# Separate short opening stages to fill the software pipeline, with the first normalise-and-transpose stage moved one tile ahead

A Trainium2 kernel in raw Bass, reviewed for correctness before it was run.

## The reference

~~~python
import numpy as np
import jax
import jax.numpy as jnp
def _softmax(x, axis=-1):
    return jax.nn.softmax(x, axis=axis)
def _gelu(x):
    return jax.nn.gelu(x, approximate=True)
def _silu(x):
    return jax.nn.silu(x)
def _sigmoid(x):
    return jax.nn.sigmoid(x)
def _layernorm(x, axis=-1, eps=1e-05):
    m = jnp.mean(x, axis=axis, keepdims=True)
    v = jnp.var(x, axis=axis, keepdims=True)
    return (x - m) / jnp.sqrt(v + eps)
def _scatter_add(tgt, idx, src, axis=0):
    return tgt.at[idx].add(src)
def _segment_sum(src, seg, n):
    return jax.ops.segment_sum(src, seg, n)
kernel_name = 'mk_seq_preln_d1_jaxref_r8_078685'
def setup_inputs(seed: int=0):
    np.random.seed(seed)
    _w = jnp.asarray
    def _L0_attn_setup():
        import jax, jax.numpy as jnp
        import numpy as np
        E = 128
        H = 16
        D = E // H
        WIN = 32
        STRIDE = 128
        G = 1
        B = 2
        L = 4097
        key = jax.random.key(seed)
        ks = jax.random.split(key, 9)
        s = 0.02
        return {'hidden_states': jax.random.normal(ks[0], (B, L, E), jnp.float32), 'Wq': jax.random.normal(ks[1], (E, E), jnp.float32) * s, 'bq': jnp.zeros((E,), jnp.float32), 'Wk': jax.random.normal(ks[2], (E, E), jnp.float32) * s, 'bk': jnp.zeros((E,), jnp.float32), 'Wv': jax.random.normal(ks[3], (E, E), jnp.float32) * s, 'bv': jnp.zeros((E,), jnp.float32), 'Wo': jax.random.normal(ks[4], (E, E), jnp.float32) * s, 'bo': jnp.zeros((E,), jnp.float32)}
    _L0_attn_in = _L0_attn_setup()
    def _L0_ffn_setup():
        import jax, jax.numpy as jnp
        import numpy as np
        NUM_EXPERTS = 8
        TOP_K = 2
        key = jax.random.key(seed)
        ks = jax.random.split(key, 5)
        B, L, E, H, N = (2, 256, 128, 256, NUM_EXPERTS)
        return {'x': jax.random.normal(ks[0], (B, L, E), dtype=jnp.float32), 'gate_kernel': jax.random.normal(ks[1], (E, N), dtype=jnp.float32) / np.sqrt(E), 'w0_kernel': jax.random.normal(ks[2], (N, E, H), dtype=jnp.float32) / np.sqrt(E), 'w1_kernel': jax.random.normal(ks[3], (N, E, H), dtype=jnp.float32) / np.sqrt(E), 'wo_kernel': jax.random.normal(ks[4], (N, H, E), dtype=jnp.float32) / np.sqrt(H)}
    _L0_ffn_in = _L0_ffn_setup()
    _d = {'L0_attn_hidden_states': _L0_attn_in['hidden_states'], 'L0_attn_Wq': _L0_attn_in['Wq'], 'L0_attn_bq': _L0_attn_in['bq'], 'L0_attn_Wk': _L0_attn_in['Wk'], 'L0_attn_bk': _L0_attn_in['bk'], 'L0_attn_Wv': _L0_attn_in['Wv'], 'L0_attn_bv': _L0_attn_in['bv'], 'L0_attn_Wo': _L0_attn_in['Wo'], 'L0_attn_bo': _L0_attn_in['bo'], 'L0_ffn_gate_kernel': _L0_ffn_in['gate_kernel'], 'L0_ffn_w0_kernel': _L0_ffn_in['w0_kernel'], 'L0_ffn_w1_kernel': _L0_ffn_in['w1_kernel'], 'L0_ffn_wo_kernel': _L0_ffn_in['wo_kernel']}
    _x0 = _d['L0_attn_hidden_states']
    _d['L0_attn_hidden_states'] = jax.random.normal(jax.random.fold_in(jax.random.key(seed), 1), (32, 256, 128), dtype=_x0.dtype)
    del _x0
    return _d
def reference(L0_attn_hidden_states, L0_attn_Wq, L0_attn_bq, L0_attn_Wk, L0_attn_bk, L0_attn_Wv, L0_attn_bv, L0_attn_Wo, L0_attn_bo, L0_ffn_gate_kernel, L0_ffn_w0_kernel, L0_ffn_w1_kernel, L0_ffn_wo_kernel):
    def _L0_attn_ref(hidden_states, Wq, bq, Wk, bk, Wv, bv, Wo, bo):
        import jax, jax.numpy as jnp
        import numpy as np
        E = 128
        H = 16
        D = E // H
        WIN = 32
        STRIDE = 128
        G = 1
        B = 2
        L = 4097
        b, seq_len, e = hidden_states.shape
        scale = 1.0 / jnp.sqrt(jnp.asarray(D, hidden_states.dtype))
        q = (hidden_states @ Wq + bq).reshape(b, seq_len, H, D)
        k = (hidden_states @ Wk + bk).reshape(b, seq_len, H, D)
        v = (hidden_states @ Wv + bv).reshape(b, seq_len, H, D)
        qg = q[:, :G]
        gw = jnp.einsum('bghd,bshd->bhgs', qg, k) * scale
        gp = jax.nn.softmax(gw, axis=-1)
        gctx = jnp.einsum('bhgs,bshd->bghd', gp, v).reshape(b, G, e)
        ql, kl, vl = (q[:, G:], k[:, G:], v[:, G:])
        Lc = seq_len - G
        num_windows = max(1, (Lc - WIN) // STRIDE + 1)
        starts = jnp.arange(num_windows) * STRIDE
        widx = starts[:, None] + jnp.arange(WIN)
        qw = ql[:, widx]
        kw = kl[:, widx]
        vw = vl[:, widx]
        aw = jnp.einsum('bwqhd,bwkhd->bwhqk', qw, kw) * scale
        ap = jax.nn.softmax(aw, axis=-1)
        ctx = jnp.einsum('bwhqk,bwkhd->bwqhd', ap, vw)
        ctx = ctx.reshape(b, num_windows * WIN, e)
        flat = widx.reshape(-1)
        local = jnp.zeros((b, Lc, e), hidden_states.dtype).at[:, flat].add(ctx)
        counts = jnp.zeros((Lc,), hidden_states.dtype).at[flat].add(1.0)
        counts = jnp.maximum(counts, 1.0)
        local = local / counts[None, :, None]
        out = jnp.concatenate([gctx, local], axis=1)
        return out @ Wo + bo
    def _L0_ffn_ref(x, gate_kernel, w0_kernel, w1_kernel, wo_kernel):
        import jax, jax.numpy as jnp
        import numpy as np
        NUM_EXPERTS = 8
        TOP_K = 2
        B, L, E = x.shape
        gate_logits = jnp.einsum('ble,en->bln', x, gate_kernel)
        top_k_weights, top_k_indices = jax.lax.top_k(gate_logits, TOP_K)
        softmax_probs = jax.nn.softmax(top_k_weights.astype(jnp.float32), axis=-1)
        weights = jnp.zeros_like(gate_logits)
        b_idx = jnp.arange(B)[:, None, None]
        l_idx = jnp.arange(L)[:, None]
        weights = weights.at[b_idx, l_idx, top_k_indices].set(softmax_probs)
        layer_w0 = jnp.einsum('ble,neh->blnh', x, w0_kernel)
        layer_w1 = jnp.einsum('ble,neh->blnh', x, w1_kernel)
        layer_mult = jax.nn.silu(layer_w0) * layer_w1
        intermediate = jnp.einsum('blnh,nhe->blne', layer_mult, wo_kernel)
        output = jnp.einsum('blne,bln->ble', intermediate, weights)
        return output
    x = L0_attn_hidden_states
    x = x + _L0_attn_ref(_layernorm(x, axis=-1), L0_attn_Wq, L0_attn_bq, L0_attn_Wk, L0_attn_bk, L0_attn_Wv, L0_attn_bv, L0_attn_Wo, L0_attn_bo)
    x = x + _L0_ffn_ref(_layernorm(x, axis=-1), L0_ffn_gate_kernel, L0_ffn_w0_kernel, L0_ffn_w1_kernel, L0_ffn_wo_kernel)
    return x
_drawn_inputs = setup_inputs
def setup_inputs(seed=0):
    import zlib
    import numpy as np
    out = dict(_drawn_inputs(seed))
    spreads = {'L0_attn_bq': (0.0, 0.8),
     'L0_attn_bk': (0.0, 0.8),
     'L0_attn_bv': (0.0, 0.317),
     'L0_attn_bo': (0.0, 0.1)}
    factors = {'L0_attn_Wq': 8.0, 'L0_attn_Wk': 8.0, 'L0_attn_Wv': 3.586}
    for name, (base, spread) in spreads.items():
        noise = np.random.default_rng([zlib.crc32(name.encode()), seed]).standard_normal(out[name].shape)
        drawn = base * np.exp(spread * noise) if base else spread * noise
        out[name] = jnp.asarray(drawn.astype(out[name].dtype))
    for name, factor in factors.items():
        out[name] = (out[name] * factor).astype(out[name].dtype)
    return out
~~~

## The kernel before

This version passed the check below.

Parts that the change does not touch are left out, as marked.

~~~python
import concourse.bass as bass
from concourse import mybir
from contextlib import ExitStack
def preln_attention_moe_kernel(
    nc: bass.Bass,
    x: bass.AP,
    wq: bass.AP,
    bq: bass.AP,
    wk: bass.AP,
    bk: bass.AP,
    wv: bass.AP,
    bv: bass.AP,
    wo: bass.AP,
    bo: bass.AP,
    gate: bass.AP,
    w0: bass.AP,
    w1: bass.AP,
    w2: bass.AP,
    out: bass.AP,
):
    fp32 = mybir.dt.float32
    fp32r = mybir.dt.float32r
    u32 = mybir.dt.uint32
    ALU = mybir.AluOpType
    ACT = mybir.ActivationFunctionType
    AX = mybir.AxisListType
    NSEQ, SEQ, E = x.shape
    NE, _, H = w0.shape
    HEADS, D, WIN = 16, 8, 32
    SCALE = float(D) ** -0.5
    EPS = 1e-5
    P = 128
    NB = 4
    TOK = NB * P
    NT = NSEQ * SEQ // TOK
    NS = TOK // SEQ
    HC = H // P
    K = NE * HC
    LEAD = 4
    LAG = 2
    HG = HEADS // 4
    QC = WIN + 1
    GR = 32
    NH = 4
    NQ = 4
    NW = 3 * NE
    x_v = x.rearrange("s l e -> (s l) e").rearrange("(t j p) e -> t p j e", j=NB, p=P)
    out_v = out.rearrange("s l e -> (s l) e").rearrange("(t j p) e -> t p j e", j=NB, p=P)
    w_rows = nc.dram_tensor("routing_rows", (NT, NE * TOK), fp32).ap()
    ctx = ExitStack()
    with ctx:
        def sb(name, shape, dt=fp32):
            return ctx.enter_context(nc.sbuf_tensor(name, shape, dt))
        def pb(name, shape, dt=fp32):
            return ctx.enter_context(nc.psum_tensor(name, shape, dt))
        def sem(name):
            return ctx.enter_context(nc.semaphore(name))
# ... lines 58 to 73 left out
        X = sb("X", [P, NT * TOK])
# ... lines 75 to 83 left out
        QT, KT = sb("QT", [P, NB, QC]), sb("KT", [P, NB, WIN])
# ... lines 85 to 97 left out
        C = sb("C", [P, NB, QC])
# ... lines 99 to 113 left out
        AB = pb("AB", [P, 2, 2, TOK])
        YB = pb("YB", [P, TOK])
# ... lines 116 to 142 left out
                             "h_hi_ready", "h_lo_ready", "Y_done"))
        yT_ready, OT_done, y_ready = sem("yT_ready"), sem("OT_done"), sem("y_ready")
        stored = [sem("stored0"), sem("stored1")]
        def need(eng, s, n):
            if not (isinstance(n, int) and n <= 0):
                eng.wait_ge(s, n)
        def tile_of(X_, a, rows=P):
            return X_[0:rows, bass.ds(a * TOK, TOK)]
        def has(a):
            return not isinstance(a, int) or 0 <= a < NT
        def most(a):
            return min(a, NT) if isinstance(a, int) else a
        def splitting(t, k):
            return isinstance(t, int) and 0 <= (t + 2) * K + k < NW
        def over_tiles(eng, macro):
            for t in range(-3, 1):
                macro(t, t % 2)
            with eng.Fori(0, (NT - 4) // 2, 1) as i:
                macro(i * 2 + 1, 1)
                macro(i * 2 + 2, 0)
            for t in range(NT - 3, NT):
                macro(t, t % 2)
        block = ctx.enter_context(nc.Block())
        @block.sync
        def _(sp):
            def load_x(a, u):
                need(sp, x_in[u], (a - u) // 2 * 16 if isinstance(a, int) else (a - u) * 8)
                sp.dma_start(tile_of(X, a).rearrange("p (j e) -> p j e", j=NB),
                             x_v[bass.ds(a, 1)].rearrange("a p j e -> (a p) j e")
                             if not isinstance(a, int) else x_v[a]).then_inc(x_in[u], 16)
            load_x(0, 0)
            for dst, src in ((Wq, wq), (Wk, wk), (Wv, wv), (Wo, wo), (G_in, gate)):
                sp.dma_start(dst[:], src).then_inc(small_in, 16)
            for dst, src in ((Bq, bq), (Bk, bk), (Bv, bv)):
                sp.dma_start(dst[:], src.rearrange("(p o) -> p o", o=1)).then_inc(small_in, 16)
            sp.dma_start(Bo[:], bo.rearrange("(o e) -> o e", o=1).broadcast_to([P, E])).then_inc(small_in, 16)
            load_x(1, 1)
            with sp.Fori(1, NT // 2, 1) as i:
                load_x(i * 2, 0)
                load_x(i * 2 + 1, 1)
            def spread_routing(a, u):
                if isinstance(a, int) and a == 1:
                    sp.wait_ge(w_lo_ready, NW + 1)
                sp.wait_ge(w_tile_ready, a + 1)
                sp.dma_start(w_rows[bass.ds(a, 1)].rearrange("o (r p) -> (o r) p", p=P), w_tile[:]).then_inc(rows_out, 16)
                sp.wait_ge(rows_out, a * 16 + 16)
                part = NE * TOK // NQ
                for q in range(NQ):
                    sp.dma_start(Wb[:, u, q * part:(q + 1) * part],
                                 w_rows[bass.ds(a, 1), q * part:(q + 1) * part].broadcast_to([P, part])).then_inc(wb_in[q], 16)
            def store(t, u):
                sp.wait_ge(y_ready, t + 1)
                dst = out_v[t] if isinstance(t, int) else out_v[bass.ds(t, 1)].rearrange("a p j e -> (a p) j e")
                sp.dma_start(dst, y_out[:, u]).then_inc(stored[u], 16)
            def macro(t, u):
                if has(t - 1):
                    store(t - 1, 1 - u)
                if has(t + 1):
                    spread_routing(t + 1, 1 - u)
            over_tiles(sp, macro)
            store(NT - 1, (NT - 1) % 2)
            for u in range(2):
                sp.wait_ge(stored[u], NT // 2 * 16)
        @block.gpsimd
        def _(pool):
            g = nc.gpsimd
            g.memset(ident[:], 0.0)
            g.memset(head_mask[:], 1.0)
            g.memset(group_mask[:], 1.0)
            g.memset(half_power[:], -0.5)
            g.memset(eps[:], EPS)
            g.memset(C[:], 0.0)
            for n in range(NE):
                g.memset(expert_no[:, n:n + 1], float(n))
            pool.drain()
            g.affine_select(out=ident[:], in_=ident[:], compare_op=ALU.not_equal, fill=1.0, base=0,
                            pattern=[[-1, P]], channel_multiplier=1).then_inc(ident_ready, 1)
# ... lines 220 to 243 left out
            def norm_scale(a, stats_ready, mv, var, rstd, mr, shift, used, ready):
                pool.wait_ge(stats_ready, a + 1)
                need(pool, used, a)
                g.tensor_tensor(var[:], mv[:, :, 1], eps[:], ALU.add)
# ... lines 248 to 252 left out
                g.tensor_scalar(shift[:], mr[:], -1.0, None, ALU.mult).then_inc(ready, 1)
            def scale1(a):
                norm_scale(a, stats1_ready, mv1, var1, rstd1, mr1, shift1, xn1_ready, scale1_ready)
            def scale2(a):
                norm_scale(a, stats2_ready, mv2, var2, rstd2, mr2, shift2, xn2_ready, scale2_ready)
            def spread_q_glob(a):
                pool.wait_ge(QT_ready, a + 1)
                need(pool, U_done, a)
                g.tensor_tensor(q_glob[:], QT[:, 0:NB:2, 0:1].broadcast_to([P, NS, GR]),
                                head_mask[:].unsqueeze(1).broadcast_to([P, NS, GR]), ALU.mult).then_inc(q_glob_ready, 1)
            def spread_q(a):
                need(pool, S_done, a)
                g.tensor_tensor(q_heads[:], QT[:, :, 1:QC].unsqueeze(2).broadcast_to([P, NB, 4, WIN]),
                                in_group[:].unsqueeze(1).unsqueeze(3).broadcast_to([P, NB, 4, WIN]), ALU.mult)
            def spread_k(a):
                pool.wait_ge(KT_ready, a + 1)
                g.tensor_tensor(k_groups[:], KT[:].unsqueeze(2).broadcast_to([P, NB, HG, WIN]),
                                group_rows[:].unsqueeze(1).unsqueeze(3).broadcast_to([P, NB, HG, WIN]),
                                ALU.mult).then_inc(qk_spread, 1)
            def add_bo(a):
                pool.wait_ge(xn1_ready, a + 1)
                xt = tile_of(X, a).rearrange("p (j e) -> p j e", j=NB)
                g.tensor_tensor(xt, xt, Bo[:].unsqueeze(1).broadcast_to([P, NB, E]), ALU.add).then_inc(bo_added, 1)
            def window_probs(a):
                pool.wait_ge(wrec_ready, a + 1)
                need(pool, wpT_ready, a)
                g.tensor_tensor(wpn[:].rearrange("p (b k) -> p b k", k=WIN), wp[:].rearrange("p (b k) -> p b k", k=WIN),
                                wrec[:].unsqueeze(2).broadcast_to([P, HG * NB, WIN]), ALU.mult).then_inc(wpn_ready, 1)
            def token_weights(a):
                pool.wait_ge(share_ready, a + 1)
                need(pool, WT_done, a)
                g.tensor_tensor(picked[:], pick[:], share[:].unsqueeze(2).broadcast_to([P, 2, NE, NB]), ALU.mult)
                pool.drain()
                g.tensor_tensor(W_tok[:], picked[:, 0], picked[:, 1], ALU.add).then_inc(W_tok_ready, 1)
            def weight(t, u, k):
                if k % (K // NQ) == 0:
                    pool.wait_ge(wb_in[k // (K // NQ)], t * 16 + 16)
                pool.wait_ge(prod_ready, t * K + k + 1)
                n = k // HC
                h = hid[:, k % NH]
                g.tensor_tensor(h, h, Wb[:, u, n * TOK:(n + 1) * TOK], ALU.mult).then_inc(hid_ready, 1)
            def macro(t, u):
                for k in range(K):
                    if has(t):
                        weight(t, u, k)
                    if k == 6 and has(t + 3):
                        scale1(t + 3)
                    if k == 4 and has(t + 2):
                        window_probs(t + 2)
                    if k == 8 and has(t + 2):
                        add_bo(t + 2)
                    if k == 11 and has(t + 3):
                        spread_q_glob(t + 3)
                    if k == 11 and has(t + 1):
                        token_weights(t + 1)
                    if k == 12 and has(t + 3):
                        spread_q(t + 3)
                    if k == 13 and has(t + 3):
                        spread_k(t + 3)
                    if k == 14 and has(t + 2):
                        scale2(t + 2)
            pool.wait_ge(small_in, 9 * 16)
            over_tiles(pool, macro)
        @block.scalar
        def _(act):
            s = nc.scalar
            def normalise1(a, u, j):
                if j == 0:
                    act.wait_ge(scale1_ready, a + 1)
                    need(act, mix_done, a - 1)
                    s.activation(idle[:, 0:1], rstd1[:, 0:1], ACT.Copy)
                ins = s.activation(xn1[:, u, j], X[:, bass.ds(a * TOK + j * E, E)], ACT.Identity,
                                   scale=rstd1[:, j:j + 1], bias=shift1[:, j:j + 1])
                if j == NB - 1:
                    ins.then_inc(xn1_ready, 1)
            def keep_xT(a):
                act.wait_ge(T1_done, a + 1)
                need(act, G_done, a)
                s.activation(xT[:], P0[:], ACT.Identity)
                win = P0[:].rearrange("p (j q) -> p j q", q=P)[:, :, 1:QC]
                s.activation(xT_win[:], win.unsqueeze(2).broadcast_to([P, NB, 4, WIN]), ACT.Identity).then_inc(xT_ready, 1)
            def keep_qk(a):
                act.wait_ge(QK_done, a + 1)
                need(act, qk_spread, a)
# ... lines 337 to 339 left out
                s.activation(KT[:], P0[:, nq:nq + NB * WIN].rearrange("p (j q) -> p j q", q=WIN), ACT.Identity,
                             bias=Bk[:, 0:1]).then_inc(KT_ready, 1)
            def keep_U(a):
                act.wait_ge(U_done, a + 1)
                need(act, sg_ready, a)
                s.activation(c_glob[:], P1[0:NS * GR, NS * GR:NS * GR + 1], ACT.Identity)
                s.activation(U[:], P1[:, 0:NS * GR], ACT.Identity).then_inc(U_ready, 1)
            def exps(a):
                act.wait_ge(sg_ready, a + 1)
                need(act, pgn_ready, a)
# ... lines 350 to 353 left out
                s.activation(wp[:], ws[:], ACT.Exp, scale=SCALE).then_inc(wp_ready, 1)
            def keep_context(a):
                act.wait_ge(CT_done, a + 1)
                need(act, O_done, a)
                s.activation(C[:, :, 1:QC], P1[:, 0:NB * WIN].rearrange("p (j q) -> p j q", q=WIN), ACT.Identity,
                             bias=Bv[:, 0:1]).then_inc(C_ready, 1)
            def split_x(a, u):
                act.wait_ge(T2_done, a + 1)
                need(act, B_done, a * K - K)
                s.activation(x_hi[:, u], P0[:], ACT.Copy).then_inc(x_hi_ready, 1)
            def keep_logits(a):
                act.wait_ge(logits_done, a + 1)
                need(act, share_ready, a)
                s.activation(lg[:], P0[:, 0:NB * NE].rearrange("p (j n) -> p j n", n=NE), ACT.Copy).then_inc(lg_ready, 1)
            def tanh(a):
                act.wait_ge(gap_ready, a + 1)
                s.activation(tanh_gap[:], gap[:], ACT.Tanh, scale=0.5).then_inc(tanh_ready, 1)
            def keep_w_tile(a):
                act.wait_ge(WT_done, a + 1)
                need(act, rows_out, a * 16)
                s.activation(w_tile[:], P2[0:NE * NB, 0:P], ACT.Copy).then_inc(w_tile_ready, 1)
            def silu(t, k):
                act.wait_ge(A_done, t * K + k + 1)
                need(act, prod_ready, t * K + k - 1)
                s.activation(sil[:, k % 2], AB[:, k % 2, 0], ACT.Silu).then_inc(sil_ready, 1)
            def split_h(t, k):
                act.wait_ge(hid_ready, t * K + k + 1)
                need(act, Y_done, t * K + k - NH + 1)
                s.activation(h_hi[:, k % NH], hid[:, k % NH], ACT.Copy).then_inc(h_hi_ready, 1)
            def split_weights(i):
                m, sl = i // NE, slice(i % NE * H, (i % NE + 1) * H)
                act.wait_ge(moe_in, 3 * 16)
                s.activation(W_hi[:, m, sl], W_in[m][:, sl], ACT.Copy).then_inc(w_hi_ready, 1)
            def macro(t, u):
                for k in range(K):
                    if has(t):
                        silu(t, k)
                    if k == 3 and has(t + 2):
                        exps(t + 2)
                    if k >= LAG and has(t):
                        split_h(t, k - LAG)
                    if k < LAG and has(t - 1):
                        split_h(t - 1, K + k - LAG)
                    if k in (7, 8) and has(t + 3):
                        for j in range(2 * (k - 7), 2 * (k - 6)):
                            normalise1(t + 3, 1 - u, j)
                    if k == 4 and has(t + 1):
                        split_x(t + 1, 1 - u)
                    if k == 8 and has(t + 1):
                        keep_logits(t + 1)
                    if k == 10 and has(t + 2):
                        keep_context(t + 2)
                    if k == 9 and has(t + 3):
                        keep_xT(t + 3)
                    if k == 11 and has(t + 3):
                        keep_qk(t + 3)
                    if k == 10 and has(t + 1):
                        tanh(t + 1)
                    if k == 14 and has(t + 3):
                        keep_U(t + 3)
                    if k == 14 and has(t + 1):
                        keep_w_tile(t + 1)
                    if splitting(t, k):
                        split_weights((t + 2) * K + k)
            act.wait_ge(small_in, 9 * 16)
            act.wait_ge(consts_ready, 1)
            act.wait_ge(wkT_done, 1)
            s.activation(WkT[:], P0[:, 0:P], ACT.Identity).then_inc(wkT_ready, 1)
            s.activation(G_hi[:], G_in[:], ACT.Copy).then_inc(w_hi_ready, 1)
            act.dma_start(W_in[0].rearrange("p (n h) -> p n h", n=NE), w0.rearrange("n e h -> e n h")).then_inc(moe_in, 16)
            act.dma_start(W_in[1].rearrange("p (n h) -> p n h", n=NE), w1.rearrange("n e h -> e n h")).then_inc(moe_in, 16)
            act.dma_start(W_in[2].rearrange("p (n e) -> p n e", e=E), w2.rearrange("n (c p) e -> p (n c) e", p=P)).then_inc(moe_in, 16)
            over_tiles(act, macro)
            for k in range(K - LAG, K):
                split_h(NT - 1, k)
        @block.vector
        def _(dve):
            v = nc.vector
            def statistics(a, stats, mv, used, ready, spare):
                need(dve, used, a)
                v.memset(idle[:, spare:spare + 1], 0.0)
                for j in range(NB):
                    v.bn_stats(stats[:, j], X[:, bass.ds(a * TOK + j * E, E)])
                dve.drain()
                for j in range(NB):
                    last = v.bn_aggr(mv[:, j], stats[:, j])
                last.then_inc(ready, 1)
            def statistics1(a, u):
                dve.wait_ge(x_in[u], (a - u) // 2 * 16 + 16 if isinstance(a, int) else (a - u) * 8 + 16)
                statistics(a, stats1, mv1, scale1_ready, stats1_ready, 2)
            def statistics2(a):
                dve.wait_ge(x1_ready, a + 1)
                statistics(a, stats2, mv2, scale2_ready, stats2_ready, 3)
            def normalise2(a):
                dve.wait_ge(scale2_ready, a + 1)
                need(dve, T2_done, a)
# ... lines 450 to 453 left out
                last.then_inc(xn2_ready, 1)
            def spread_v(a):
                dve.wait_ge(V_done, a + 1)
                need(dve, CT_done, a)
                v.tensor_tensor(v_heads[:].rearrange("p w (c m) -> p (w c) m", m=4 * D),
                                P1[:].rearrange("p (b m) -> p b m", m=4 * D),
                                group_mask[:].unsqueeze(1).broadcast_to([P, HG * NB, 4 * D]), ALU.mult).then_inc(v_heads_ready, 1)
            def global_scores(a):
                dve.wait_ge(G_done, a + 1)
                dve.wait_ge(U_ready, a + 1)
# ... lines 464 to 468 left out
                v.tensor_scalar(gshift[:], gmax[:], -SCALE, None, ALU.mult).then_inc(sg_ready, 1)
            def window_scores(a):
                dve.wait_ge(S_done, a + 1)
                need(dve, wp_ready, a)
# ... lines 473 to 475 left out
                v.tensor_tensor(ws[:].rearrange("p (b k) -> p b k", k=WIN), sc,
                                wmax[:].unsqueeze(2).broadcast_to([P, HG * NB, WIN]), ALU.subtract).then_inc(ws_ready, 1)
            def global_probs(a):
                dve.wait_ge(pg_ready, a + 1)
                need(dve, pgT_done, a)
                v.reciprocal(grec[:], gsum[:])
                dve.drain()
                v.tensor_scalar(pgn[:], pg[:], grec[:, 0:1], None, ALU.mult).then_inc(pgn_ready, 1)
            def window_sums(a):
                dve.wait_ge(wp_ready, a + 1)
                need(dve, wpn_ready, a)
                v.tensor_reduce(wsum[:], wp[:].rearrange("p (b k) -> p b k", k=WIN), AX.X, ALU.add)
                dve.drain()
                v.reciprocal(wrec[:], wsum[:]).then_inc(wrec_ready, 1)
            def turn_probs(a):
                dve.wait_ge(wpn_ready, a + 1)
                need(dve, CT_done, a)
                v.transpose(wpT[:], wpn[:]).then_inc(wpT_ready, 1)
            def keep_pgT(a):
                dve.wait_ge(pgT_done, a + 1)
                need(dve, mix_done, a)
                v.tensor_copy(pgT[:], P2[:, 0:2 * NS * GR].rearrange("p (c r) -> p c r", c=2)).then_inc(pgT_ready, 1)
            def keep_mix(a):
                dve.wait_ge(mix_done, a + 1)
                need(dve, Z_done, a)
                v.tensor_copy(gmix[:], P2[:, 0:NS * GR]).then_inc(gmix_ready, 1)
            def global_context(a):
                dve.wait_ge(Z_done, a + 1)
                need(dve, O_done, a)
# ... lines 505 to 509 left out
                v.tensor_scalar(C[:, 0:NB:2, 0], zctx[:], Bv[:, 0:1], None, ALU.add).then_inc(zctx_ready, 1)
            def add_attention(a):
                dve.wait_ge(O_done, a + 1)
                dve.wait_ge(bo_added, a + 1)
                xt = tile_of(X, a, QC)
                v.tensor_tensor(xt, xt, P0[0:QC, :], ALU.add).then_inc(x1_ready, 1)
            def rest_x(a, u):
                dve.wait_ge(x_hi_ready, a + 1)
                need(dve, B_done, a * K - K)
                v.tensor_tensor(x_lo[:, u], P0[:], x_hi[:, u], ALU.subtract).then_inc(x_lo_ready, 1)
            def top_two(a):
                dve.wait_ge(lg_ready, a + 1)
                need(dve, W_tok_ready, a)
                v.memset(idle[:, 4:5], 0.0)
                for j in range(NB):
                    v.max(top[:, j], lg[:, j])
                dve.drain()
                v.tensor_tensor(gap[:], top[:, :, 0], top[:, :, 1], ALU.subtract).then_inc(gap_ready, 1)
                for j in range(NB):
                    v.max_index(top_no[:, j], top[:, j], lg[:, j])
# ... lines 530 to 532 left out
                for r in range(2):
                    v.tensor_tensor(pick[:, r], expert_no[:].unsqueeze(2).broadcast_to([P, NE, NB]),
                                    top_nof[:, :, r].unsqueeze(1).broadcast_to([P, NE, NB]), ALU.is_equal)
            def shares(a):
                dve.wait_ge(tanh_ready, a + 1)
                v.tensor_scalar(share[:, 0], tanh_gap[:], 0.5, 0.5, ALU.mult, ALU.add)
# ... lines 539 to 544 left out
            def rest_h(t, k):
                dve.wait_ge(h_hi_ready, t * K + k + 1)
                v.tensor_tensor(h_lo[:, k % NH], hid[:, k % NH], h_hi[:, k % NH], ALU.subtract).then_inc(h_lo_ready, 1)
            def keep_y(t):
                dve.wait_ge(Y_done, t * K + K)
# ... lines 550 to 555 left out
            def macro(t, u):
                for k in range(K):
                    if has(t):
                        product(t, k)
                        if k >= LAG:
                            rest_h(t, k - LAG)
                    if k < LAG and has(t - 1):
                        rest_h(t - 1, K + k - LAG)
                    if k == 0 and has(t + 1):
                        normalise2(t + 1)
                    if k == 1 and has(t + 2):
                        global_scores(t + 2)
                    if k == 2 and has(t - 1):
                        keep_y(t - 1)
                    if k == 5 and has(t + 3):
                        statistics1(t + 3, 1 - u)
                    if k == 3 and has(t + 2):
                        window_sums(t + 2)
                    if k == 4 and has(t + 2):
                        global_probs(t + 2)
                    if k == 4 and has(t + 1):
                        rest_x(t + 1, 1 - u)
                    if k == 6 and has(t + 2):
                        turn_probs(t + 2)
                    if k == 7 and has(t + 2):
                        keep_pgT(t + 2)
                    if k == 7 and has(t - 1):
                        finish(t - 1, 1 - u)
                    if k == 9 and has(t + 2):
                        keep_mix(t + 2)
                    if k == 9 and has(t + 1):
                        top_two(t + 1)
                    if k == 11 and has(t + 1):
                        shares(t + 1)
                    if k == 11 and has(t + 2):
                        global_context(t + 2)
                    if k == 11 and has(t + 3):
                        spread_v(t + 3)
                    if k == 13 and has(t + 2):
                        add_attention(t + 2)
                    if k == 14 and has(t + 2):
                        statistics2(t + 2)
                    if k == 15 and has(t + 3):
                        window_scores(t + 3)
                    if k == K - 1 and isinstance(t, int) and t == -3:
                        dve.wait_ge(w_hi_ready, 1)
                        v.tensor_tensor(G_lo[:], G_in[:], G_hi[:], ALU.subtract).then_inc(w_lo_ready, 1)
                    if splitting(t, k):
                        rest_weights((t + 2) * K + k)
            def rest_weights(i):
                m, sl = i // NE, slice(i % NE * H, (i % NE + 1) * H)
                dve.wait_ge(w_hi_ready, i + 2)
                v.tensor_tensor(W_lo[:, m, sl], W_in[m][:, sl], W_hi[:, m, sl], ALU.subtract).then_inc(w_lo_ready, 1)
            dve.wait_ge(consts_ready, 1)
            over_tiles(dve, macro)
            for k in range(K - LAG, K):
                rest_h(NT - 1, k)
            keep_y(NT - 1)
            finish(NT - 1, (NT - 1) % 2)
        @block.tensor
        def _(pe):
            mm = nc.tensor.matmul
            def turn_x1(a, u):
                pe.wait_ge(xn1_ready, a + 1)
                need(pe, lg_ready, a - 1)
                for j in range(NB):
                    last = nc.tensor.transpose(P0[:, j * P:(j + 1) * P], xn1[:, u, j], ident[:])
                last.then_inc(T1_done, 1)
            def project_qk(a):
                pe.wait_ge(xT_ready, a + 1)
                xw = xT[:].rearrange("p (j q) -> p j q", q=P)
                nq = NB * QC
                mm(P0[:, 0:nq], Wq[:], xw[:, :, 0:QC], start=True, stop=True)
                mm(P0[:, nq:nq + NB * WIN], Wk[:], xw[:, :, 1:QC], start=True, stop=True).then_inc(QK_done, 1)
            def project_v(a):
                pe.wait_ge(xT_ready, a + 1)
                need(pe, C_ready, a)
                for w in range(NB):
                    last = mm(P1[:, w * E:(w + 1) * E], xT_win[:, w].rearrange("p r k -> p (r k)"), Wv[:], start=True, stop=True)
                last.then_inc(V_done, 1)
            def fold_keys(a):
                pe.wait_ge(q_glob_ready, a + 1)
                pe.wait_ge(v_heads_ready, a + 1)
                qg = q_glob[:].rearrange("p s h -> p (s h)")
                mm(P1[:, 0:NS * GR], WkT[:], qg, start=True, stop=True)
                mm(P1[0:NS * GR, NS * GR:NS * GR + 1], qg, Bk[:], start=True, stop=True).then_inc(U_done, 1)
            def score_global(a):
                pe.wait_ge(U_ready, a + 1)
                need(pe, w_tile_ready, a - 1)
# ... lines 645 to 649 left out
                last.then_inc(G_done, 1)
            def score_windows(a):
                pe.wait_ge(qk_spread, a + 1)
                pe.wait_ge(U_ready, a + 1)
# ... lines 654 to 656 left out
                last.then_inc(S_done, 1)
            def turn_global_probs(a):
                pe.wait_ge(pgn_ready, a + 1)
                pe.wait_ge(sg_ready, a + 1)
# ... lines 661 to 663 left out
                last.then_inc(pgT_done, 1)
            def mix_global(a, u):
                pe.wait_ge(pgT_ready, a + 1)
                for b in range(NS):
# ... lines 668 to 670 left out
                last.then_inc(mix_done, 1)
            def project_mix(a):
                pe.wait_ge(gmix_ready, a + 1)
                mm(P2[:, 0:NS * GR], Wv[:], gmix[:], start=True, stop=True).then_inc(Z_done, 1)
            def window_context(a):
                pe.wait_ge(wpT_ready, a + 1)
                pe.wait_ge(v_heads_ready, a + 1)
                need(pe, y_ready, a - 2)
                for w in range(NB):
                    for c in range(HG):
                        col = (w * HG + c) * WIN
                        last = mm(P1[32 * c:32 * (c + 1), w * WIN:(w + 1) * WIN], v_heads[:, w, 32 * c:32 * (c + 1)],
                                  wpT[:, col:col + WIN], start=True, stop=True)
                last.then_inc(CT_done, 1)
            def project_out(a):
                pe.wait_ge(C_ready, a + 1)
                pe.wait_ge(zctx_ready, a + 1)
                pe.wait_ge(KT_ready, most(a + 2))
                for j in range(NB):
                    last = mm(P0[0:QC, j * E:(j + 1) * E], C[:, j], Wo[:], start=True, stop=True)
                last.then_inc(O_done, 1)
            def turn_x2(a):
                pe.wait_ge(xn2_ready, a + 1)
                for j in range(NB):
                    last = nc.tensor.transpose(P0[:, j * P:(j + 1) * P], xn2[:, j], ident[:])
                last.then_inc(T2_done, 1)
            def score_experts(a, u):
                pe.wait_ge(x_lo_ready, a + 1)
                for j in range(NB):
                    sl = slice(j * P, (j + 1) * P)
                    dst = P0[:, j * NE:(j + 1) * NE]
                    mm(dst, x_hi[:, u, sl], G_hi[:], start=True, stop=False)
                    mm(dst, x_hi[:, u, sl], G_lo[:], start=False, stop=False)
                    last = mm(dst, x_lo[:, u, sl], G_hi[:], start=False, stop=True)
                last.then_inc(logits_done, 1)
            def turn_weights(a):
                pe.wait_ge(W_tok_ready, a + 1)
                pe.wait_ge(zctx_ready, most(a + 2))
# ... lines 709 to 719 left out
            def three(dst, w_hi, w_lo, m_hi, m_lo, start, stop):
                mm(dst, w_hi, m_hi, start=start, stop=False)
                mm(dst, w_hi, m_lo, start=False, stop=False)
                return mm(dst, w_lo, m_hi, start=False, stop=stop)
            def up(t, u, k):
                if k == 0:
                    pe.wait_ge(x_lo_ready, t + 1)
                    if isinstance(t, int) and t == 0:
                        pe.wait_ge(w_lo_ready, NW + 1)
                need(pe, prod_ready, t * K + k - 1)
                sl = slice(k * P, (k + 1) * P)
                three(AB[:, k % 2, 0], W_hi[:, 0, sl], W_lo[:, 0, sl], x_hi[:, u], x_lo[:, u], True, True).then_inc(A_done, 1)
                three(AB[:, k % 2, 1], W_hi[:, 1, sl], W_lo[:, 1, sl], x_hi[:, u], x_lo[:, u], True, True).then_inc(B_done, 1)
            def down(t, k):
                pe.wait_ge(h_lo_ready, t * K + k + 1)
# ... lines 735 to 739 left out
            def macro(t, u):
                for k in range(K):
                    if has(t) and k + LEAD < K:
                        up(t, u, k + LEAD)
                    if has(t + 1) and k + LEAD >= K:
                        up(t + 1, 1 - u, k + LEAD - K)
                    if k == 0 and has(t + 1):
                        turn_x2(t + 1)
                    if k == 1 and has(t - 1):
                        turn_y(t - 1)
                    if k == 3 and has(t + 2):
                        turn_global_probs(t + 2)
                    if k == 3 and has(t + 1):
                        score_experts(t + 1, 1 - u)
                    if k == 5 and has(t + 2):
                        window_context(t + 2)
                    if k == 5 and has(t + 3):
                        turn_x1(t + 3, 1 - u)
                    if k == 4 and has(t + 2):
                        mix_global(t + 2, u)
                    if k == 6 and has(t + 3):
                        project_qk(t + 3)
                    if k == 7 and has(t + 3):
                        project_v(t + 3)
                    if k == 7 and has(t + 2):
                        project_mix(t + 2)
                    if k == 9 and has(t + 3):
                        fold_keys(t + 3)
                    if k == 9 and has(t + 1):
                        turn_weights(t + 1)
                    if k == 9 and has(t + 2):
                        project_out(t + 2)
                    if k == 11 and has(t + 3):
                        score_windows(t + 3)
                    if k == 12 and has(t + 3):
                        score_global(t + 3)
                    if has(t):
                        down(t, k)
            pe.wait_ge(ident_ready, 1)
            pe.wait_ge(small_in, 9 * 16)
            nc.tensor.transpose(P0[:, 0:P], Wk[:], ident[:]).then_inc(wkT_done, 1)
            pe.wait_ge(wkT_ready, 1)
            over_tiles(pe, macro)
            turn_y(NT - 1)
_INS = ['L0_attn_hidden_states', 'L0_attn_Wq', 'L0_attn_bq', 'L0_attn_Wk', 'L0_attn_bk', 'L0_attn_Wv', 'L0_attn_bv',
        'L0_attn_Wo', 'L0_attn_bo', 'L0_ffn_gate_kernel', 'L0_ffn_w0_kernel', 'L0_ffn_w1_kernel', 'L0_ffn_wo_kernel']
def kernel(**inputs):
    import numpy as _np
    import concourse.bacc as _bacc
    from concourse import mybir as _mybir
    from concourse.bass_utils import run_bass_kernel_spmd as _run
    nc = _bacc.Bacc("TRN2", target_bir_lowering=False, num_devices=1)
    arrays, args = {}, []
    for name in _INS:
        a = _np.ascontiguousarray(inputs[name])
        arrays[f"in_{name}_dram"] = a
        args.append(nc.dram_tensor(f"in_{name}_dram", a.shape, _mybir.dt.from_np(a.dtype), kind="ExternalInput").ap())
    shape = tuple(inputs['L0_attn_hidden_states'].shape)
    args.append(nc.dram_tensor("out_0_dram", shape, _mybir.dt.float32, kind="ExternalOutput").ap())
# ... lines 799 to 802 left out
~~~

## The change

The pipeline used to be filled by running the full 16-step macro for t = -3, -2, -1 with many of its steps empty. The change gives each engine its own `opening` routine for those three trips, listing only the work that exists, in an order meant to shorten the start-up. The statistics, normalisation, transpose and `xT` copy of a tile run one tile earlier there, so tile 0's run before the loop and macro 0 skips that stage through `has_front`. The splitting of the expert weights into high and low parts is dealt out in groups of three across the last two opening trips, and extra waits cover the new order in which PSUM bank `P0` is used.

~~~diff
--- before.py
+++ after.py
@@ -151,13 +151,18 @@
         def has(a):
             return not isinstance(a, int) or 0 <= a < NT
         def most(a):
             return min(a, NT) if isinstance(a, int) else a
-        def splitting(t, k):
-            return isinstance(t, int) and 0 <= (t + 2) * K + k < NW
-        def over_tiles(eng, macro):
-            for t in range(-3, 1):
-                macro(t, t % 2)
+        def weight_parts(t, place):
+            n = NW // 8
+            first = ((t + 2) * 4 + place) * n
+            return range(first, first + n) if t >= -2 else range(0)
+        def has_front(t):
+            return has(t + 3) and not (isinstance(t, int) and t == 0)
+        def over_tiles(eng, opening, macro):
+            for t in range(-3, 0):
+                opening(t, t % 2)
+            macro(0, 0)
             with eng.Fori(0, (NT - 4) // 2, 1) as i:
                 macro(i * 2 + 1, 1)
                 macro(i * 2 + 2, 0)
             for t in range(NT - 3, NT):
@@ -198,9 +203,12 @@
                 if has(t - 1):
                     store(t - 1, 1 - u)
                 if has(t + 1):
                     spread_routing(t + 1, 1 - u)
-            over_tiles(sp, macro)
+            def opening(t, u):
+                if has(t + 1):
+                    spread_routing(t + 1, 1 - u)
+            over_tiles(sp, opening, macro)
             store(NT - 1, (NT - 1) % 2)
             for u in range(2):
                 sp.wait_ge(stored[u], NT // 2 * 16)
         @block.gpsimd
@@ -294,9 +302,9 @@
             def macro(t, u):
                 for k in range(K):
                     if has(t):
                         weight(t, u, k)
-                    if k == 6 and has(t + 3):
+                    if k == 6 and has_front(t):
                         scale1(t + 3)
                     if k == 4 and has(t + 2):
                         window_probs(t + 2)
                     if k == 8 and has(t + 2):
@@ -310,10 +318,23 @@
                     if k == 13 and has(t + 3):
                         spread_k(t + 3)
                     if k == 14 and has(t + 2):
                         scale2(t + 2)
+            def opening(t, u):
+                spread_q_glob(t + 3)
+                spread_q(t + 3)
+                spread_k(t + 3)
+                if has(t + 2):
+                    window_probs(t + 2)
+                    add_bo(t + 2)
+                scale1(t + 4)
+                if has(t + 1):
+                    token_weights(t + 1)
+                if has(t + 2):
+                    scale2(t + 2)
+            scale1(0)
             pool.wait_ge(small_in, 9 * 16)
-            over_tiles(pool, macro)
+            over_tiles(pool, opening, macro)
         @block.scalar
         def _(act):
             s = nc.scalar
             def normalise1(a, u, j):
@@ -379,12 +400,13 @@
             def split_h(t, k):
                 act.wait_ge(hid_ready, t * K + k + 1)
                 need(act, Y_done, t * K + k - NH + 1)
                 s.activation(h_hi[:, k % NH], hid[:, k % NH], ACT.Copy).then_inc(h_hi_ready, 1)
-            def split_weights(i):
-                m, sl = i // NE, slice(i % NE * H, (i % NE + 1) * H)
+            def split_weights(parts):
                 act.wait_ge(moe_in, 3 * 16)
-                s.activation(W_hi[:, m, sl], W_in[m][:, sl], ACT.Copy).then_inc(w_hi_ready, 1)
+                for i in parts:
+                    m, sl = i // NE, slice(i % NE * H, (i % NE + 1) * H)
+                    s.activation(W_hi[:, m, sl], W_in[m][:, sl], ACT.Copy).then_inc(w_hi_ready, 1)
             def macro(t, u):
                 for k in range(K):
                     if has(t):
                         silu(t, k)
@@ -393,18 +415,18 @@
                     if k >= LAG and has(t):
                         split_h(t, k - LAG)
                     if k < LAG and has(t - 1):
                         split_h(t - 1, K + k - LAG)
-                    if k in (7, 8) and has(t + 3):
+                    if k in (7, 8) and has_front(t):
                         for j in range(2 * (k - 7), 2 * (k - 6)):
                             normalise1(t + 3, 1 - u, j)
                     if k == 4 and has(t + 1):
                         split_x(t + 1, 1 - u)
                     if k == 8 and has(t + 1):
                         keep_logits(t + 1)
                     if k == 10 and has(t + 2):
                         keep_context(t + 2)
-                    if k == 9 and has(t + 3):
+                    if k == 9 and has_front(t):
                         keep_xT(t + 3)
                     if k == 11 and has(t + 3):
                         keep_qk(t + 3)
                     if k == 10 and has(t + 1):
@@ -412,19 +434,43 @@
                     if k == 14 and has(t + 3):
                         keep_U(t + 3)
                     if k == 14 and has(t + 1):
                         keep_w_tile(t + 1)
-                    if splitting(t, k):
-                        split_weights((t + 2) * K + k)
+            def opening(t, u):
+                keep_qk(t + 3)
+                if has(t + 2):
+                    exps(t + 2)
+                    split_weights(weight_parts(t, 0))
+                if has(t + 1):
+                    split_x(t + 1, 1 - u)
+                if has(t + 2):
+                    split_weights(weight_parts(t, 1))
+                if has(t + 1):
+                    keep_logits(t + 1)
+                    tanh(t + 1)
+                if has(t + 2):
+                    keep_context(t + 2)
+                    split_weights(weight_parts(t, 2))
+                for j in range(NB):
+                    normalise1(t + 4, u, j)
+                if has(t + 1):
+                    keep_w_tile(t + 1)
+                keep_U(t + 3)
+                if has(t + 2):
+                    split_weights(weight_parts(t, 3))
+                keep_xT(t + 4)
             act.wait_ge(small_in, 9 * 16)
             act.wait_ge(consts_ready, 1)
             act.wait_ge(wkT_done, 1)
             s.activation(WkT[:], P0[:, 0:P], ACT.Identity).then_inc(wkT_ready, 1)
             s.activation(G_hi[:], G_in[:], ACT.Copy).then_inc(w_hi_ready, 1)
             act.dma_start(W_in[0].rearrange("p (n h) -> p n h", n=NE), w0.rearrange("n e h -> e n h")).then_inc(moe_in, 16)
             act.dma_start(W_in[1].rearrange("p (n h) -> p n h", n=NE), w1.rearrange("n e h -> e n h")).then_inc(moe_in, 16)
             act.dma_start(W_in[2].rearrange("p (n e) -> p n e", e=E), w2.rearrange("n (c p) e -> p (n c) e", p=P)).then_inc(moe_in, 16)
-            over_tiles(act, macro)
+            for j in range(NB):
+                normalise1(0, 0, j)
+            keep_xT(0)
+            over_tiles(act, opening, macro)
             for k in range(K - LAG, K):
                 split_h(NT - 1, k)
         @block.vector
         def _(dve):
@@ -566,9 +612,9 @@
                     if k == 1 and has(t + 2):
                         global_scores(t + 2)
                     if k == 2 and has(t - 1):
                         keep_y(t - 1)
-                    if k == 5 and has(t + 3):
+                    if k == 5 and has_front(t):
                         statistics1(t + 3, 1 - u)
                     if k == 3 and has(t + 2):
                         window_sums(t + 2)
                     if k == 4 and has(t + 2):
@@ -596,19 +642,48 @@
                     if k == 14 and has(t + 2):
                         statistics2(t + 2)
                     if k == 15 and has(t + 3):
                         window_scores(t + 3)
-                    if k == K - 1 and isinstance(t, int) and t == -3:
-                        dve.wait_ge(w_hi_ready, 1)
-                        v.tensor_tensor(G_lo[:], G_in[:], G_hi[:], ALU.subtract).then_inc(w_lo_ready, 1)
-                    if splitting(t, k):
-                        rest_weights((t + 2) * K + k)
-            def rest_weights(i):
-                m, sl = i // NE, slice(i % NE * H, (i % NE + 1) * H)
-                dve.wait_ge(w_hi_ready, i + 2)
-                v.tensor_tensor(W_lo[:, m, sl], W_in[m][:, sl], W_hi[:, m, sl], ALU.subtract).then_inc(w_lo_ready, 1)
+            def rest_weights(parts):
+                for i in parts:
+                    m, sl = i // NE, slice(i % NE * H, (i % NE + 1) * H)
+                    dve.wait_ge(w_hi_ready, i + 2)
+                    v.tensor_tensor(W_lo[:, m, sl], W_in[m][:, sl], W_hi[:, m, sl], ALU.subtract).then_inc(w_lo_ready, 1)
+            def opening(t, u):
+                if has(t + 2):
+                    global_scores(t + 2)
+                if has(t + 1):
+                    normalise2(t + 1)
+                if t == -3:
+                    dve.wait_ge(w_hi_ready, 1)
+                    v.tensor_tensor(G_lo[:], G_in[:], G_hi[:], ALU.subtract).then_inc(w_lo_ready, 1)
+                statistics1(t + 4, u)
+                rest_weights(weight_parts(t, 0))
+                if has(t + 2):
+                    window_sums(t + 2)
+                    global_probs(t + 2)
+                if has(t + 1):
+                    rest_x(t + 1, 1 - u)
+                if has(t + 2):
+                    turn_probs(t + 2)
+                    keep_pgT(t + 2)
+                rest_weights(weight_parts(t, 1))
+                if has(t + 1):
+                    top_two(t + 1)
+                    shares(t + 1)
+                if has(t + 2):
+                    keep_mix(t + 2)
+                    global_context(t + 2)
+                spread_v(t + 3)
+                if has(t + 2):
+                    add_attention(t + 2)
+                    statistics2(t + 2)
+                rest_weights(weight_parts(t, 2))
+                window_scores(t + 3)
+                rest_weights(weight_parts(t, 3))
             dve.wait_ge(consts_ready, 1)
-            over_tiles(dve, macro)
+            statistics1(0, 0)
+            over_tiles(dve, opening, macro)
             for k in range(K - LAG, K):
                 rest_h(NT - 1, k)
             keep_y(NT - 1)
             finish(NT - 1, (NT - 1) % 2)
@@ -616,9 +691,13 @@
         def _(pe):
             mm = nc.tensor.matmul
             def turn_x1(a, u):
                 pe.wait_ge(xn1_ready, a + 1)
-                need(pe, lg_ready, a - 1)
+                if isinstance(a, int) and a <= 3:
+                    need(pe, x1_ready, a - 1)
+                    need(pe, lg_ready, a - 2)
+                else:
+                    pe.wait_ge(lg_ready, a - 1)
                 for j in range(NB):
                     last = nc.tensor.transpose(P0[:, j * P:(j + 1) * P], xn1[:, u, j], ident[:])
                 last.then_inc(T1_done, 1)
             def project_qk(a):
@@ -685,13 +764,18 @@
             def project_out(a):
                 pe.wait_ge(C_ready, a + 1)
                 pe.wait_ge(zctx_ready, a + 1)
                 pe.wait_ge(KT_ready, most(a + 2))
+                if isinstance(a, int):
+                    need(pe, lg_ready, a)
                 for j in range(NB):
                     last = mm(P0[0:QC, j * E:(j + 1) * E], C[:, j], Wo[:], start=True, stop=True)
                 last.then_inc(O_done, 1)
             def turn_x2(a):
                 pe.wait_ge(xn2_ready, a + 1)
+                if isinstance(a, int) and a <= 1:
+                    pe.wait_ge(KT_ready, 3)
+                    need(pe, xT_ready, 4 * a)
                 for j in range(NB):
                     last = nc.tensor.transpose(P0[:, j * P:(j + 1) * P], xn2[:, j], ident[:])
                 last.then_inc(T2_done, 1)
             def score_experts(a, u):
@@ -752,9 +836,9 @@
                     if k == 3 and has(t + 1):
                         score_experts(t + 1, 1 - u)
                     if k == 5 and has(t + 2):
                         window_context(t + 2)
-                    if k == 5 and has(t + 3):
+                    if k == 5 and has_front(t):
                         turn_x1(t + 3, 1 - u)
                     if k == 4 and has(t + 2):
                         mix_global(t + 2, u)
                     if k == 6 and has(t + 3):
@@ -774,13 +858,38 @@
                     if k == 12 and has(t + 3):
                         score_global(t + 3)
                     if has(t):
                         down(t, k)
+            def opening(t, u):
+                project_qk(t + 3)
+                if has(t + 1):
+                    turn_x2(t + 1)
+                if has(t + 2):
+                    turn_global_probs(t + 2)
+                if has(t + 1):
+                    score_experts(t + 1, 1 - u)
+                if has(t + 2):
+                    mix_global(t + 2, u)
+                    window_context(t + 2)
+                    project_mix(t + 2)
+                project_v(t + 3)
+                if has(t + 2):
+                    project_out(t + 2)
+                if has(t + 1):
+                    turn_weights(t + 1)
+                fold_keys(t + 3)
+                score_windows(t + 3)
+                score_global(t + 3)
+                turn_x1(t + 4, u)
+                if has(t + 1):
+                    for k in range(LEAD):
+                        up(t + 1, 1 - u, k)
             pe.wait_ge(ident_ready, 1)
             pe.wait_ge(small_in, 9 * 16)
             nc.tensor.transpose(P0[:, 0:P], Wk[:], ident[:]).then_inc(wkT_done, 1)
             pe.wait_ge(wkT_ready, 1)
-            over_tiles(pe, macro)
+            turn_x1(0, 0)
+            over_tiles(pe, opening, macro)
             turn_y(NT - 1)
 _INS = ['L0_attn_hidden_states', 'L0_attn_Wq', 'L0_attn_bq', 'L0_attn_Wk', 'L0_attn_bk', 'L0_attn_Wv', 'L0_attn_bv',
         'L0_attn_Wo', 'L0_attn_bo', 'L0_ffn_gate_kernel', 'L0_ffn_w0_kernel', 'L0_ffn_w1_kernel', 'L0_ffn_wo_kernel']
 def kernel(**inputs):
~~~

## The check

The check is the build for the chip, then a run in the instruction-level simulator with its race detector on. The run must end, and the outputs must be finite and agree with the reference within bounds. The ways it can end:

A. it passes
B. a data race: two accesses to the same memory (SBUF, PSUM or DRAM) that nothing orders, a PSUM bank conflict among them
C. a semaphore race: a wait that different increments can meet, or an increment or clear that is not ordered with a wait and can change what the wait sees
D. deadlock or hang: instructions wait on each other for ever, whether the build finds the cycle, the simulator stops, or the run times out
E. NaN or inf turns up in an output or on the way
F. wrong values: finite, but they differ from the reference by more than the check allows
G. a read of memory that was never written or still holds another tile's data, or an access out of bounds
H. the build refuses the kernel: no space, an operand or instruction that the hardware rules do not allow, or a check of the builder such as low-precision accumulation
I. the chip stops the program with an error

## The review, before the run

Constants: NT = 16, K = 16, NW = 24. `opening` runs for t = -3, -2, -1, then `macro(0, 0)`, six loop trips, and t = 13..15.

**Counts and parity, safe.** `weight_parts` gives 0..11 at t = -2 and 12..23 at t = -1. With G first, `w_hi_ready` and `w_lo_ready` reach 25. Tile t+4 has the parity of t, so `normalise1(t + 4, u, j)` and `statistics1(t + 4, u)` use the right slot. `need(act, mix_done, a - 1)` still protects `xn1`.

**Deadlock, safe.** All five engines were followed through the openings.
- `turn_x1(3)` precedes `up(0, 0, k)` on PE. The `prod_ready` waits of up(0,2) and up(0,3) are therefore met once ACT and DVE enter macro 0.
- At t = -1, `tanh(0)` needs `gap_ready`. That needs `keep_logits(0)` and split places 0 and 1, all earlier on ACT.
- `score_global(2)` needs `w_tile_ready` 1, and `turn_weights(0)` comes earlier on PE.

**W_in, probably safe.** Its allocation is not shown. `sp.wait_ge(w_lo_ready, NW + 1)` at a == 1 suggests it shares `Wb[:, 1]`. `spread_routing(0, 0)` now runs before the last weight groups are finished, but it fills only `Wb[:, 0]`.

**P1 and P2, safe.** `project_v` waits on `C_ready`, `fold_keys` on `v_heads_ready` and `score_windows` on `U_ready`. In P2, `zctx_ready`, `sg_ready` and `w_tile_ready` separate successive users as before.

**P0, the least trusted place.** Five PE stages share this bank, and ACT or DVE drains each one.
- t = -3: `turn_x1(1)` has no direct wait for `keep_qk(0)`. PE has already waited on `qk_spread` 1, which follows `KT_ready` 1. Safe.
- t = -2: `project_out(0)` waits on `KT_ready` 2, and `turn_x1(2)` waits on `x1_ready` 1. Safe.
- t = -1: `turn_x2(0)` waits on `KT_ready` 3, `project_out(1)` on `lg_ready` 1, and `turn_x1(3)` on `x1_ready` 2. Safe.
- Macro 0, k = 0: `turn_x2(1)` waits on `xT_ready` 4. Safe.
- Macro 0, k = 3: `score_experts(1)` writes logits to `P0[:, 0:32]`. ACT reads them in `keep_logits(1)` at its k = 8.
- Macro 0, k = 6: `project_qk(3)` writes `P0[:, 0:nq]` with nq = 132, then the K columns after it. Its only wait is `pe.wait_ge(xT_ready, a + 1)`, that is `xT_ready` 4, which was already met at k = 0.

In the old order, `turn_x1(3)` stood between these two at k = 5 and waited for `lg_ready` 2, so `project_qk` inherited that order. `has_front(0)` is now false and `turn_x1(3)` ran during t = -1, where it asks only for `lg_ready` 1. The new `need(pe, lg_ready, a)` in `project_out(2)` does ask for 2, but it stands at k = 9, after the overwrite.

Could another wait supply the order?
- The strongest `up` wait before `project_qk(3)` is up(0,10), which needs `prod_ready` 9. That is product(0,8), which needs silu(0,8). On ACT, silu(0,8) precedes `keep_logits(1)`.
- down(0,5) needs `h_lo_ready` 6, hence split_h(0,5) at ACT k = 7, also earlier.
- `mix_global(2)` and `window_context(2)` depend on DVE steps at k ≤ 7, while DVE first waits on `lg_ready` 2 in `top_two(1)` at k = 9.
- The first ACT signals after `keep_logits(1)` reach PE through up(0,11) or down(0,7), both at k = 7.

No chain therefore runs from the ACT read to the PE write of the same columns. PE's write and ACT's read also meet in one bank and the same quadrants; the Trainium skill's PSUM page says hardware raises an error for such an overlap rather than arbitrating. The likely timing lets ACT read first, because six 512-column matmuls stand before `project_qk(3)`. The values may well be right, but the accesses remain unordered, and a race detector should report them.

From trip 1 on, `turn_x1` takes the branch `pe.wait_ge(lg_ready, a - 1)` and the order returns.

**Numerics and operands.** The arithmetic, shapes and dtypes of each stage are unchanged.

Chances: A 8, B 83, C 2, D 3, E 0.5, F 2, G 1, H 0.4, I 0.1.

Forecast: B

## The result

The version failed with a data race.

~~~text
PsumBankConflict: PSUM bank conflict (core 0): PE WRITE(P0) and the earlier Activation READ(P0) both use PSUM bank 5, partitions 0-31, and nothing orders them: the earlier instruction is Activation instruction #99 and engine PE is only synchronized with Activation instructions through #97. Two engines may not access one 2048-byte PSUM bank within the same 32-partition quadrant at the same time, reads included and whether or not their bytes overlap (here partitions 0-127 on Activation and 0-127 on PE): the bank is one single-ported RAM per partition and the hardware does not arbitrate. On trn2 the NEFF runs to completion and NRT reports TRAINIUM_NC_ERROR_TYPE_PSUM_COLLISION (NRT_EXEC_COMPLETED_WITH_ERR, code 1004), a colliding read can return corrupted data and a colliding Activation or DVE write is mostly dropped; measured for every pairing of a PE write, an Activation read or write and a DVE read or write in one block, clean across quadrants and across banks. Order the two with a semaphore wait, or put them on different banks. (neuron-cc's scheduler fences such pairs, in a pass concourse does not run; Tile serializes the accesses to each PSUM bank.)
Prior Instruction I-961 : ACT Activation wait:S[share_ready]>=1 out=[dt.float32@lg_set:[[32, 128], [1, 32]]] in=[dt.float32@P0_set:[[512, 128], [1, 32]], 0, 1, 0] func=ActivationFunctionType.Copy  update:S[lg_ready]++1
Current Instruction I-3593 :  PE Matmult wait:S[xT_ready]>=4 out=[dt.float32@P0_set:[[512, 128], [1, 132]]] in=[dt.float32@xT_set:[[512, 128], [128, 4], [1, 33]], dt.float32@Wq_set:[[128, 128], [1, 128]]] start_tensor_calc=True stop_tensor_calc=True tile_size=(128, 128) tile_position=(0, 0) 
~~~

## The repair

A later version passed the same check. Against the failing version:

~~~diff
--- before.py
+++ after.py
@@ -696,18 +696,20 @@
                     need(pe, x1_ready, a - 1)
                     need(pe, lg_ready, a - 2)
                 else:
                     pe.wait_ge(lg_ready, a - 1)
                 for j in range(NB):
                     last = nc.tensor.transpose(P0[:, j * P:(j + 1) * P], xn1[:, u, j], ident[:])
                 last.then_inc(T1_done, 1)
             def project_qk(a):
                 pe.wait_ge(xT_ready, a + 1)
+                if isinstance(a, int) and a == 3:
+                    pe.wait_ge(lg_ready, 2)
                 xw = xT[:].rearrange("p (j q) -> p j q", q=P)
                 nq = NB * QC
                 mm(P0[:, 0:nq], Wq[:], xw[:, :, 0:QC], start=True, stop=True)
                 mm(P0[:, nq:nq + NB * WIN], Wk[:], xw[:, :, 1:QC], start=True, stop=True).then_inc(QK_done, 1)
             def project_v(a):
                 pe.wait_ge(xT_ready, a + 1)
                 need(pe, C_ready, a)
                 for w in range(NB):
                     last = mm(P1[:, w * E:(w + 1) * E], xT_win[:, w].rearrange("p r k -> p (r k)"), Wv[:], start=True, stop=True)
~~~

## Why

**The fault.** The change moves the first stage of tile 3 out of macro 0, and two orders over PSUM bank `P0` go with it. The pair that is left unordered is this:

- ACT, in `keep_logits(1)` at k = 8 of `macro(0, 0)`: `s.activation(lg[:], P0[:, 0:NB * NE]...` with `.then_inc(lg_ready, 1)`. It reads columns 0..31.
- PE, in `project_qk(3)` at k = 6 of the same macro: `mm(P0[:, 0:nq], Wq[:], xw[:, :, 0:QC], start=True, stop=True)`. It writes columns 0..131.

The tool text matches. The prior instruction reads 32 columns of `P0` under `share_ready>=1`, which is `need(act, share_ready, a)` with a = 1. The current one writes 132 columns under `xT_ready>=4`, which is `a + 1` with a = 3.

**Before the change.** At t = 0, `turn_x1(3)` ran at PE k = 5 and waited for `lg_ready` 2, which is the end of `keep_logits(1)`. The wait on `xT_ready` 4 gave the same order again, because `keep_xT(3)` ran at ACT k = 9, after `keep_logits(1)` at k = 8.

**After the change.** `has_front(0)` is false. `turn_x1(3)` and `keep_xT(3)` run in `opening(-1, ...)`, before any macro.

- `turn_x1(3)` now asks for `xn1_ready` 4, `x1_ready` 2 and `lg_ready` 1.
- `xT_ready` reaches 4 before ACT starts macro 0. The wait in `project_qk` reads as before but no longer says anything about `keep_logits(1)`.
- The new `need(pe, lg_ready, a)` in `project_out(2)` asks for 2, but it stands at k = 9, after the overwrite.

The last tie from ACT to PE before the write is `up(0, 10)`, which waits for `prod_ready` 9 and so for `silu(0, 8)`. In ACT's code for k = 8, `silu(0, 8)`, `split_h(0, 6)` and `keep_logits(1)` follow one another. The message says PE is synchronized through #97 while the read is #99, which fits this order if waits are not counted as instructions. The left-out lines prevent a full count.

**The repair.** It adds two lines to `project_qk`: `if isinstance(a, int) and a == 3:` and `pe.wait_ge(lg_ready, 2)`.

- The increment to 2 sits on the reading activation itself, so the matmul cannot start until the read is complete. This is a real cure: the wait orders both the shared bank and the overwritten columns, and does not merely quiet the check.
- It closes no cycle. `keep_logits(1)` needs `logits_done` 2, which PE raises at k = 3, and the ACT work before it needs PE only up to `up(0, 8)` at k = 4 and `down(0, 2)`. The later version passed.
- Only tile 3 needs it. Tiles 0 to 2 are projected in the openings. From t = 1 on, `turn_x1` waits for `lg_ready` a - 1 before `project_qk`, and `keep_xT` again follows `keep_logits` on ACT.

The repair touches nothing else. The weight groups, the opening order on each engine, and the added waits in `turn_x1`, `project_out` and `turn_x2` stay as they were, and the later version passed with them.

**Not settled.** No run shows whether the values would have been wrong. The message calls the ACT read the earlier access, which is the simulator's order; the order on a chip is not shown.

## On a chip

It could do harm on a chip: the Trainium skill's page "PSUM — Partial Sum Buffer" says a TensorE write and a ScalarE read of one bank and quadrant at the same time raise a collision error, and that the read mostly returns wrong data. The code adds that a PE write which came first would overwrite logits columns not yet read, and so disturb the choice of experts. Whether the two would really meet in time on a chip is not shown.

## The review in hindsight

The forecast was right, and the tool named the same pair: the `keep_logits(1)` read and the first matmul of `project_qk(3)`.

The deciding step was listing the users of `P0` stage by stage and asking at each one what wait it inherits. For macro 0 that gave "`xT_ready` 4, which was already met at k = 0", and then the search for another chain ended at `silu(0, 8)` through `up(0, 10)`. The message's gap between #97 and #99 agrees with that search. Comparing the wait in `project_out(2)` by place as well as by value also mattered, since it asks for the right count three steps too late.

One account is incomplete. The review says that in the old order `turn_x1(3)` supplied the order and "so `project_qk` inherited that order". The old wait on `xT_ready` 4 supplied it as well, because `keep_xT(3)` at ACT k = 9 followed `keep_logits(1)` at k = 8. The change removed both covers at once. This did not affect the forecast.

## What to carry to other kernels

When a pipeline stage is moved earlier or skipped for one trip, list the waits inside it and find every later user of the same PSUM bank that relied on them and has no wait of its own that still gives that order. A wait whose text is unchanged can lose its meaning: check where its increment now stands in the producer's program order. Walk the hand-over trip between prologue and steady state separately, and compare an added wait by its place in the code as well as by its count.
